# A change to a kernel

A Trainium2 kernel in Tile for eight cores. Each change is traced through the code before it is run; then its result is given, and at the end why.

## The inputs

From the reference program:

~~~python
kernel_name = 'mk_rec_standalone_d1_rec_r8_928428'
~~~

The reference program's inputs, by name, type and shape, before any split over the cores:

~~~text
r_strength: bfloat16 [512, 4, 4]
r_x: bfloat16 [512, 256]
L0_rec_er_W1: bfloat16 [256, 256]
L0_rec_er_b1: bfloat16 [256]
L0_rec_er_g1: bfloat16 [256]
L0_rec_er_be1: bfloat16 [256]
L0_rec_er_W2: bfloat16 [2048, 256]
L0_rec_er_b2: bfloat16 [2048]
L0_rec_ei_W1: bfloat16 [256, 256]
L0_rec_ei_b1: bfloat16 [256]
L0_rec_ei_g1: bfloat16 [256]
L0_rec_ei_be1: bfloat16 [256]
L0_rec_ei_W2: bfloat16 [2048, 256]
L0_rec_ei_b2: bfloat16 [2048]
L0_rec_Wq_r: bfloat16 [512, 512]
L0_rec_bq_r: bfloat16 [512]
L0_rec_Wq_i: bfloat16 [512, 512]
L0_rec_bq_i: bfloat16 [512]
L0_rec_Wk_r: bfloat16 [512, 512]
L0_rec_bk_r: bfloat16 [512]
L0_rec_Wk_i: bfloat16 [512, 512]
L0_rec_bk_i: bfloat16 [512]
L0_rec_Wv_r: bfloat16 [512, 512]
L0_rec_bv_r: bfloat16 [512]
L0_rec_Wv_i: bfloat16 [512, 512]
L0_rec_bv_i: bfloat16 [512]
L0_rec_Wo_r: bfloat16 [512, 512]
L0_rec_bo_r: bfloat16 [512]
L0_rec_Wo_i: bfloat16 [512, 512]
L0_rec_bo_i: bfloat16 [512]
L0_rec_int_Wr: bfloat16 [4, 512, 512]
L0_rec_int_Wi: bfloat16 [4, 512, 512]
L0_rec_meas_Mr: bfloat16 [512, 512]
L0_rec_meas_Mi: bfloat16 [512, 512]
L0_rec_post_W: bfloat16 [512, 512]
L0_rec_post_b: bfloat16 [512]
L0_rec_post_g: bfloat16 [512]
L0_rec_post_be: bfloat16 [512]
~~~

## The kernel

This version passes the check below.

~~~python
import numpy as np
import ml_dtypes
from concourse import mybir
AF = mybir.ActivationFunctionType
OP = mybir.AluOpType
AX = mybir.AxisListType
ET = mybir.EngineType
BF = mybir.dt.bfloat16
F32 = mybir.dt.float32
ALL = ("core_a", "core_b", "hbm")
P = "L0_rec_"
TINY = 2.0 ** -60
LNEXP = "natural_log_exp_and_others"
def input_shard_spec():
    return {"r_x": (ALL, None), "r_strength": (ALL, None, None)}
def _ap(t):
    return t[tuple(slice(None) for _ in t.shape)]
def _consts():
    c = np.zeros((128, 432), np.float32)
    p = np.arange(128)
    c[p, p] = 1.0
    for m in range(64):
        c[m + 64, 128 + m] = 1.0
        c[m, 128 + 64 + m] = -1.0
    c[p, 256 + p % 32] = 1.0
    c[p, 288 + p % 8] = 1.0
    c[p, 296 + p % 64] = 1.0
    c[p, 360 + p % 64] = -1.0
    c[:, 424:432] = np.where(p[:, None] % 8 == np.arange(8)[None], 0.0, -1e30)
    return c.astype(ml_dtypes.bfloat16)
def kernel(tc, ins, outs):
    with tc.manual_schedule(engines={ET.PE, ET.Activation, ET.DVE, ET.SP, ET.Pool}):
        _body(tc, ins, outs)
SEGS = ((0, 2, 256), (1, 4, 128), (3, 4, 128))
QS = ((0, 0, slice(0, 256, 2)), (0, 128, slice(256, 512, 2)), (1, 0, slice(1, 512, 4)), (2, 0, slice(3, 512, 4)))
def _body(tc, ins, outs):
    nc = tc.nc
    I = lambda n: _ap(ins[P + n])
    cdram = nc.inline_tensor(_consts(), "kconsts")
    with tc.sbuf_pool(name="w", bufs=1) as wp, tc.sbuf_pool(name="k", bufs=2) as kp, \
            tc.psum_pool(name="ps", bufs=8) as pp:
        def bank(dt=F32, n=512):
            return pp.tile([128, n], dt, name="bank", tag="bank")
        mm = nc.tensor.matmul
        V, A_, G = nc.vector, nc.scalar, nc.gpsimd
        rowt = wp.tile([1, 2, 256], BF, name="rowt")
        one1 = wp.tile([1, 64], BF, name="one1")
        V.memset(one1[:], 1.0)
        browA = wp.tile([128, 128], BF, name="browA")
        V.memset(browA[:], 0.0)
        zero = wp.tile([128, 512], BF, name="zero")
        V.memset(zero[:], 0.0)
        browB = wp.tile([128, 128], BF, name="browB")
        V.memset(browB[:], 0.0)
        cst = wp.tile([128, 432], BF, name="cst")
        ident = cst[:, 0:128]
        perm = cst[:, 128:256]
        msk = cst[:, 288:296]
        d64 = cst[:, 296:360]
        xn = wp.tile([64, 256], BF, name="xn")
        w1n = wp.tile([128, 2, 2, 256], BF, name="w1n")
        a128 = lambda n: I(n).rearrange("(a b) -> a b", b=128)
        a64 = lambda n: I(n).rearrange("(a b) -> a b", b=64)
        w2T = wp.tile([128, 2, 2, 2048], BF, name="w2T")
        w2n = wp.tile([128, 2, 16, 256], BF, name="w2n")
        G.dma_start(out=cst[:], in_=cdram[:, :])
        nc.sync.dma_start(out=xn[:], in_=_ap(ins["r_x"]))
        A_.dma_start(out=w1n[:, 0], in_=I("er_W1").rearrange("(c p) k -> p c k", p=128))
        nc.sync.dma_start(out=w1n[:, 1], in_=I("ei_W1").rearrange("(c p) k -> p c k", p=128))
        for r, t in enumerate(("er", "ei")):
            G.dma_start(out=rowt[:, r], in_=I(t + "_b1").unsqueeze(0))
        for r, t in enumerate(("er", "ei")):
            for g in range(4):
                nc.sync.dma_start(out=w2n[:, r, 4 * g:4 * g + 4],
                                  in_=I(t + "_W2")[512 * g:512 * g + 512].rearrange("(c p) k -> p c k", p=128))
        for r, t in enumerate(("er", "ei")):
            (A_ if r == 0 else G).dma_start(out=browA[2 * r:2 * r + 2, :], in_=a128(t + "_g1"))
            (A_ if r == 0 else G).dma_start(out=browA[4 + 2 * r:6 + 2 * r, :], in_=a128(t + "_be1"))
        for r, t in enumerate(("er", "ei")):
            (A_ if r == 0 else G).dma_start(out=browA[32 + 16 * r:48 + 16 * r, :], in_=a128(t + "_b2"))
        for o, nm in ((0, "bq"), (8, "bk")):
            for r, t in enumerate(("_r", "_i")):
                G.dma_start(out=browB[o:o + 8, 64 * r:64 * r + 64], in_=a64(nm + t))
        for r, t in enumerate(("_r", "_i")):
            G.dma_start(out=browB[16 + 4 * r:20 + 4 * r, :], in_=a128("bv" + t))
        A_.preload_act_table(AF.Gelu)
        st = wp.tile([128, 2, 4], BF, name="st")
        pbt = wp.tile([128, 3, 256], BF, name="pbt")
        BD = wp.tile([128, 8, 2, 128], BF, name="BD")
        def late_loads():
            for r, t in enumerate(("_r", "_i")):
                for o, nm in ((32, "bq"), (36, "bk")):
                    G.dma_start(out=browB[o + 2 * r:o + 2 * r + 2, :], in_=a128(nm + t)[0:2])
            for r, t in enumerate(("_r", "_i")):
                G.dma_start(out=browB[24 + 4 * r:28 + 4 * r, :], in_=a128("bo" + t))
            G.memset(BD[:], 0.0)
        def later_loads():
            for i in range(2):
                G.dma_start(out=st[64 * i:64 * i + 64],
                            in_=_ap(ins["r_strength"]).rearrange("b (s i) j -> i b s j", i=2)[i])
            for k, t in enumerate(("post_b", "post_g", "post_be")):
                for o in range(2):
                    G.dma_start(out=pbt[64 * o:64 * o + 64, k],
                                in_=I(t)[256 * o:256 * o + 256].unsqueeze(0).broadcast_to([64, 256]))
        wq = {}
        for nm in ("Wq", "Wk", "Wv", "Wo"):
            wq[nm] = wp.tile([128, 2, 4, 512], BF, name=nm)
            for r, t in enumerate(("_r", "_i")):
                nc.sync.dma_start_transpose(out=wq[nm][:, r], in_=I(nm + t))
        iw = []
        for s, (e0, es, w) in enumerate(SEGS):
            iw.append([wp.tile([128, 4, 4, w], BF, name=f"iw{s}{k}") for k in range(2)])
            for k, t in enumerate(("int_Wr", "int_Wi")):
                nc.sync.dma_start_transpose(out=iw[s][k][:].rearrange("p c n e -> p c (n e)"),
                                            in_=I(t).rearrange("n e k -> (n e) k")[e0::es])
        mw = wp.tile([128, 2, 4, 512], BF, name="mw")
        for r, t in enumerate(("meas_Mr", "meas_Mi")):
            nc.sync.dma_start_transpose(out=mw[:, r], in_=I(t))
        pw = wp.tile([128, 4, 512], BF, name="pw")
        nc.sync.dma_start_transpose(out=pw[:], in_=I("post_W"))
        onec = wp.tile([128, 1], BF, name="onec")
        V.memset(onec[:], 1.0)
        e8 = wp.tile([128, 1], F32, name="e8")
        V.memset(e8[:], 1e-8)
        l8 = wp.tile([128, 1], F32, name="l8")
        V.memset(l8[:], float(np.log(0.125)))
        nh = wp.tile([128, 1], F32, name="nh")
        V.memset(nh[:], -0.5)
        tny = wp.tile([128, 1], F32, name="tny")
        V.memset(tny[:], TINY)
        def warm(n, w=512):
            wb = bank()
            for _ in range(n):
                mm(wb[:, 0:w], lhsT=zero[:, 0:128], rhs=zero[:, 0:w], start=True, stop=True)
        def rsqrt_pool(out, in_, eps, sgn=None):
            t = kp.tile([128, 1], F32, name="rsq")
            if sgn is None:
                V.tensor_scalar(t[:], in_, eps, None, OP.add)
            else:
                V.tensor_scalar(t[:], in_, sgn, eps, OP.mult, OP.add)
            G.tensor_tensor(out, t[:], nh[:], OP.pow)
        warm(6)
        tb = bank(BF, 1024)
        for c in range(2):
            nc.tensor.transpose(tb[:, 64 * c:64 * c + 64], xn[:, 128 * c:128 * c + 128], ident[0:64, 0:64])
        xT = wp.tile([128, 2, 64], BF, name="xT")
        V.tensor_copy(xT[:].rearrange("p a b -> p (a b)"), tb[:, 0:128])
        w1T = wp.tile([128, 2, 2, 256], BF, name="w1T")
        for r in range(2):
            tw = bank(BF, 1024)
            for k in range(2):
                for c in range(2):
                    nc.tensor.transpose(tw[:, 256 * k + 128 * c:256 * k + 128 * c + 128],
                                        w1n[:, r, c, 128 * k:128 * k + 128], ident)
            V.tensor_copy(w1T[:, r].rearrange("p a b -> p (a b)"), tw[:, 0:512])
        def w2t(r, g, eng):
            tw = bank(BF, 1024)
            for k in range(2):
                for c in range(4):
                    nc.tensor.transpose(tw[:, 512 * k + 128 * c:512 * k + 128 * c + 128],
                                        w2n[:, r, 4 * g + c, 128 * k:128 * k + 128], ident)
            if eng is None:
                A_.copy(w2T[:, r, 0, 512 * g:512 * g + 512], tw[:, 0:512])
                V.tensor_copy(w2T[:, r, 1, 512 * g:512 * g + 512], tw[:, 512:1024])
            else:
                eng(w2T[:, r, :, 512 * g:512 * g + 512], tw[:].rearrange("p (k m) -> p k m", k=2))
        hp = bank()
        for r in range(2):
            mm(hp[64 * r:64 * r + 64, 0:256], lhsT=one1[:], rhs=rowt[:, r], start=True, stop=False)
        for r in range(2):
            for k in range(2):
                mm(hp[64 * r:64 * r + 64, 0:256], lhsT=xT[:, k, :], rhs=w1T[:, r, k, :], start=False, stop=(k == 1))
        bs = kp.tile([128, 6], F32, name="bs")
        mv = kp.tile([128, 2], F32, name="mv")
        V.bn_stats(bs[:], hp[:, 0:256])
        V.bn_aggr(mv[:], bs[:])
        rst = kp.tile([128, 1], F32, name="rst")
        rsqrt_pool(rst[:], mv[:, 1:2], 1e-5)
        late_loads()
        w2t(0, 0, A_.copy)
        w2t(0, 1, V.tensor_copy)
        bps = bank(BF, 1024)
        nc.tensor.transpose(bps[:, 0:128], browA[:], ident)
        bcA = wp.tile([128, 64], F32, name="bcA")
        xh = wp.tile([128, 256], BF, name="xh")
        V.tensor_scalar(xh[:], hp[:, 0:256], mv[:, 0:1], rst[:], OP.subtract, OP.mult)
        V.tensor_copy(bcA[:], bps[:, 0:64])
        w2t(0, 2, A_.copy)
        w2t(0, 3, V.tensor_copy)
        tp = bank(BF, 1024)
        for c in range(2):
            nc.tensor.transpose(tp[:, 128 * c:128 * c + 128], xh[:, 128 * c:128 * c + 128], ident)
        hT = wp.tile([128, 2, 2, 64], BF, name="hT")
        for r in range(2):
            for c in range(2):
                A_.activation(hT[:, r, c, :], tp[:, 128 * c + 64 * r:128 * c + 64 * r + 64], AF.Gelu,
                              bias=bcA[:, 4 + 2 * r + c:5 + 2 * r + c], scale=bcA[:, 2 * r + c:2 * r + c + 1])
        sT = wp.tile([128, 2, 4, 256], BF, name="sT")
        def sproj(r):
            sps = [bank(), bank()]
            vec = (r,)
            for hb in range(2):
                for cc in range(2):
                    if hb not in vec:
                        a = 32 + 16 * r + 2 * hb + cc
                        sel = ident[:, a:a + 13:4].unsqueeze(1).unsqueeze(3).broadcast_to([128, 8, 4, 8])
                        mm(sps[hb][:, 256 * cc:256 * cc + 256], lhsT=browA[:], rhs=sel, start=(cc == 0), stop=False,
                           skip_group_check=True)
            for n, hb in ((0, 0), (0, 1), (1, 0), (1, 1), (2, 0), (2, 1), (3, 0), (3, 1)):
                for cc in range(2):
                    o = sps[hb][:, 256 * cc:256 * cc + 256].rearrange("p (g n b) -> p n g b", g=8, n=4)[:, n]
                    m0 = n * 512 + (2 * hb + cc) * 128
                    for k in range(2):
                        mm(o, lhsT=w2T[:, r, k, m0:m0 + 128], rhs=hT[:, r, k, :],
                           start=(hb in vec and k == 0 and n == 0 and cc == 0), stop=(k == 1), skip_group_check=True)
                if r == 0 and (n, hb) == (1, 1):
                    w2t(1, 2, V.tensor_copy)
                if n == 3:
                    dst = sT[:, r, 2 * hb:2 * hb + 2, :]
                    if hb in vec:
                        for cc in range(2):
                            a = 32 + 16 * r + 2 * hb + cc
                            V.tensor_tensor(dst[:, cc].rearrange("p (g n b) -> p g n b", g=8, n=4),
                                            sps[hb][:, 256 * cc:256 * cc + 256].rearrange(
                                                "p (g n b) -> p g n b", g=8, n=4),
                                            bcA[:, a:a + 13:4].unsqueeze(1).unsqueeze(3).broadcast_to([128, 8, 4, 8]),
                                            OP.add)
                    else:
                        A_.copy(dst.rearrange("p a b -> p (a b)"), sps[hb][:])
        w2t(1, 0, V.tensor_copy)
        w2t(1, 1, A_.copy)
        sproj(0)
        w2t(1, 3, V.tensor_copy)
        sproj(1)
        bpb = bank(BF, 1024)
        nc.tensor.transpose(bpb[:, 0:128], browB[:], ident)
        bcB = wp.tile([128, 40], F32, name="bcB")
        V.tensor_copy(bcB[:], bpb[:, 0:40])
        S = wp.tile([128, 2, 2, 128], BF, name="S")
        avg = wp.tile([128, 2, 64], F32, name="avg")
        def build_s():
            G.tensor_tensor(S[:].rearrange("p a c (j b) -> p (a c j) b", b=64),
                            st[:].rearrange("p a j -> p (a j)").unsqueeze(2).broadcast_to([128, 8, 64]),
                            d64.unsqueeze(1).broadcast_to([128, 8, 64]), OP.mult)
            G.tensor_scalar(avg[:], d64.unsqueeze(1).broadcast_to([128, 2, 64]), 1.0 / 512, None, OP.mult)
        qT = wp.tile([128, 8, 256], BF, name="qT")
        qP = wp.tile([128, 8, 256], BF, name="qP")
        kT = wp.tile([128, 8, 256], BF, name="kT")
        vv = wp.tile([128, 2, 2, 512], BF, name="vv")
        def proj(nm, dst, bo, hp_, eng):
            ps = bank()
            for q in range(2):
                h = 2 * hp_ + q
                for k in range(4):
                    for r in range(2):
                        mm(ps[64 * r:64 * r + 64, 256 * q:256 * q + 256], lhsT=wq[nm][:, r, k, 64 * h:64 * h + 64],
                           rhs=sT[:, r, k, :], start=(k == 0), stop=(k == 3))
            if eng == 0:
                for q in range(2):
                    h = 2 * hp_ + q
                    A_.activation(dst[:, h, :], ps[:, 256 * q:256 * q + 256], AF.Identity, bias=bcB[:, bo + h:bo + h + 1])
            else:
                V.tensor_tensor(dst[:, 2 * hp_:2 * hp_ + 2, :], ps[:].rearrange("p (a b) -> p a b", a=2),
                                bcB[:, bo + 2 * hp_:bo + 2 * hp_ + 2].unsqueeze(2).broadcast_to([128, 2, 256]), OP.add)
            return ps
        def qturn(hs):
            V.tensor_copy(qP[0:64, hs, :], qT[64:128, hs, :])
            V.tensor_scalar(qP[64:128, hs, :], qT[0:64, hs, :], -1.0, None, OP.mult)
        def pair(nm, dst, r, b0, engs):
            ps = bank()
            for p in range(2):
                for k in range(4):
                    mm(ps[:, 256 * p:256 * p + 256], lhsT=wq[nm][:, r, k, 128 * p:128 * p + 128], rhs=sT[:, r, k, :],
                       start=(p == 0 and k == 0), stop=(k == 3), skip_group_check=True)
            b0 += 2 * r
            for o in range(2):
                sl = slice(64 * o, 64 * o + 64)
                if engs[o] == 0:
                    for p in range(2):
                        A_.activation(dst[64 * r:64 * r + 64, 2 * p + o, :], ps[sl, 256 * p:256 * p + 256], AF.Identity,
                                      bias=bcB[sl, b0 + p:b0 + p + 1])
                else:
                    V.tensor_tensor(dst[64 * r:64 * r + 64, o:4:2, :], ps[sl].rearrange("p (a b) -> p a b", a=2),
                                    bcB[sl, b0:b0 + 2].unsqueeze(2).broadcast_to([64, 2, 256]), OP.add)
        def scores(hc):
            sc = bank()
            mm(sc[:], lhsT=ident,
               rhs=cst[:, 424:432].unsqueeze(1).broadcast_to([128, 64, 8]), start=True, stop=False,
               skip_group_check=True)
            for a in range(2):
                lq = (qT, qP)[a]
                for hh in range(4):
                    h = 4 * hc + hh
                    for t in range(2):
                        c0 = 256 * a + 32 * (2 * hh + t)
                        for j in range(4):
                            g = 128 * t + 32 * j
                            mm(sc[32 * j:32 * j + 32, c0:c0 + 32],
                               lhsT=lq[:, h, g:g + 32], rhs=kT[:, h, g:g + 32], start=False, stop=True,
                               skip_group_check=True)
            return sc
        def softmax_ops(hc, sc):
            red = kp.tile([128, 64], F32, name="red")
            m2 = kp.tile([128, 32], F32, name="m2")
            mg = kp.tile([128, 8, 4], F32, name="mg")
            mx = kp.tile([128, 8], F32, name="mx")
            sm = kp.tile([128, 8], F32, name="sm")
            wt = kp.tile([128, 8, 4], BF, name="wt")
            we = kp.tile([128, 8, 32], BF, name="we")
            wT = kp.tile([128, 8, 32], BF, name="wT")
            def bd(j, eng):
                o = BD[32 * j:32 * j + 32, 4 * hc:4 * hc + 4, :, 32 * j:32 * j + 32].rearrange("p h t f -> p (h t) f")
                eng(o, wT[32 * j:32 * j + 32])
            return dict(
                red=lambda: V.tensor_reduce(red[:], sc[:].rearrange("p (g b) -> p g b", b=8), AX.X, OP.max),
                sq=lambda: V.tensor_tensor(red[:], red[:], red[:], OP.mult),
                m2=lambda: V.tensor_tensor(m2[:], red[:, 0:32], red[:, 32:64], OP.add),
                ln=lambda: A_.activation(m2[:], m2[:], AF.Ln, bias=e8[:]),
                mag=lambda: A_.activation(mg[:].rearrange("p a b -> p (a b)"), m2[:], AF.Exp, bias=l8[:], scale=0.5),
                mx=lambda: V.tensor_reduce(mx[:], mg[:], AX.X, OP.max),
                sub=lambda: V.tensor_tensor(mg[:], mg[:], mx[:].unsqueeze(2).broadcast_to([128, 8, 4]), OP.subtract),
                exp=lambda: A_.activation(mg[:], mg[:], AF.Exp),
                sum=lambda: V.tensor_reduce(sm[:], mg[:], AX.X, OP.add),
                rec=lambda: V.reciprocal(sm[:], sm[:]),
                wt=lambda: V.tensor_tensor(wt[:], mg[:], sm[:].unsqueeze(2).broadcast_to([128, 8, 4]), OP.mult),
                we=lambda: V.tensor_tensor(we[:].rearrange("p a (b c) -> p (a b) c", c=8),
                                           wt[:].rearrange("p a b -> p (a b)").unsqueeze(2).broadcast_to([128, 32, 8]),
                                           msk.unsqueeze(1).broadcast_to([128, 32, 8]), OP.mult),
                tr=lambda: V.transpose(wT[:].rearrange("p a b -> p (a b)"), we[:].rearrange("p a b -> p (a b)")),
                bd0=lambda: [bd(j, V.tensor_copy) for j in range(2)],
                bd1=lambda: [bd(j, V.tensor_copy) for j in range(2, 4)],
                bdx=lambda: [bd(j, e) for j, e in enumerate((V.tensor_copy, G.tensor_copy, V.tensor_copy, G.tensor_copy))],
                bdm=lambda: [bd(j, e) for j, e in enumerate((V.tensor_copy, V.tensor_copy, A_.copy, G.tensor_copy))],
            )
        def steps(ops, names):
            for n in names.split():
                ops[n]()
        def vproj(t, r, eng):
            ps = bank()
            for k in range(4):
                mm(ps[:], lhsT=sT[:, r, k, 128 * t:128 * t + 128], rhs=wq["Wv"][:, r, k, :], start=(k == 0), stop=(k == 3))
            (A_.copy if eng == 0 else V.tensor_copy)(vv[:, t, r, :], ps[:])
        oT = [wp.tile([128, 4, 256], BF, name=f"oT{r}") for r in range(2)]
        def attn_out(hc, r, obs):
            for cc in range(2):
                ob = obs[r, cc] = bank()
                for t in range(2):
                    for par in range(2):
                        h = 4 * hc + 2 * cc + par
                        mm(ob[64 * par:64 * par + 64, 128 * t:128 * t + 128],
                           lhsT=vv[:, t, r, 64 * h:64 * h + 64], rhs=BD[:, h, t, :], start=True, stop=True)
        def out_evac(hc, r, cc, ob, eng):
            b = bcB[:, 16 + 4 * r + 2 * hc + cc:17 + 4 * r + 2 * hc + cc]
            if eng == 0:
                A_.activation(oT[r][:, 2 * hc + cc, :], ob[:, 0:256], AF.Identity, bias=b)
            else:
                V.tensor_scalar(oT[r][:, 2 * hc + cc, :], ob[:, 0:256], b, None, OP.add)
        aT = [wp.tile([128, 4, 4, 2, 32], BF, name=f"aT{r}") for r in range(3)]
        wops = {}
        def wo(hc, r, ep):
            if hc == 0:
                wops[r, ep] = bank()
            ps = wops[r, ep]
            for e2 in range(2):
                ec = 2 * ep + e2
                o = ps[:, 256 * e2:256 * e2 + 256].rearrange("p (n g f) -> p g n f", n=4, g=8)
                for c in (2 * hc, 2 * hc + 1):
                    mm(o, lhsT=wq["Wo"][:, r, c, 128 * ec:128 * ec + 128], rhs=oT[r][:, c, :],
                       start=(c == 0 and e2 == 0), stop=(c == 3), skip_group_check=True)
            if hc == 1:
                b0 = 24 + 4 * r + 2 * ep
                dst = aT[r][:, 2 * ep:2 * ep + 2].rearrange("p e n t f -> p e (n t f)")
                if r == 1:
                    for e2 in range(2):
                        A_.activation(dst[:, e2], ps[:, 256 * e2:256 * e2 + 256], AF.Identity,
                                      bias=bcB[:, b0 + e2:b0 + e2 + 1])
                else:
                    V.tensor_tensor(dst, ps[:].rearrange("p (e f) -> p e f", e=2),
                                    bcB[:, b0:b0 + 2].unsqueeze(2).broadcast_to([128, 2, 256]), OP.add)
        def neg(ep):
            V.tensor_scalar(aT[2][:, 2 * ep:2 * ep + 2].rearrange("p e n t f -> p (e n t f)"),
                            aT[1][:, 2 * ep:2 * ep + 2].rearrange("p e n t f -> p (e n t f)"), -1.0, None, OP.mult)
        RI = [None] * 4
        def integ(q_, w):
            s, c0, _ = QS[q_]
            if RI[q_] is None:
                RI[q_] = bank()
            kq = [(k, q) for k in range(4) for q in range(2)]
            if q_ == 0:
                kq = [(k + 2 * g, q) for g in range(2) for q in (1, 0) for k in range(2)]
            for i, (k, q) in enumerate(kq):
                a = aT[((0, 2), (1, 0))[q][w]]
                for n in range(4):
                    h, f = 64 * (n % 2), 256 * q + 128 * (n // 2)
                    mm(RI[q_][h:h + 64, f:f + 128], lhsT=a[:, k, n].rearrange("p t f -> p (t f)"),
                       rhs=iw[s][w][:, k, n, c0:c0 + 128], start=(w == 0 and i == 0 and n < 2),
                       stop=(w == 1 and k == 3), skip_group_check=True)
        class Quarter:
            def __init__(self, i):
                self.i = i
                self.sq = wp.tile([128, 2, 256], BF, name=f"sqr{i}")
                self.rib = wp.tile([128, 2, 256], BF, name=f"rib{i}")
                self.m2 = wp.tile([128, 256], BF, name=f"mq{i}")
                self.lg = wp.tile([128, 256], F32, name=f"lg{i}")
                self.rv = wp.tile([128, 256], BF, name=f"rv{i}")
                self.z = wp.tile([128, 256], BF, name=f"z{i}")
                self.u = wp.tile([128, 2, 256], BF, name=f"u{i}")
                self.c = wp.tile([128, 2, 256], BF, name=f"c{i}")
            def sq3(self):
                A_.activation(self.sq[:].rearrange("p q f -> p (q f)"), RI[self.i][:], AF.Square)
                V.tensor_tensor(self.m2[:], self.sq[:, 0], self.sq[:, 1], OP.add)
                A_.copy(self.rib[:].rearrange("p q f -> p (q f)"), RI[self.i][:])
            def sqr(self, rib_act):
                A_.activation(self.sq[:].rearrange("p q f -> p (q f)"), RI[self.i][:], AF.Square)
                V.tensor_tensor(self.m2[:], self.sq[:, 0], self.sq[:, 1], OP.add)
                (A_.copy if rib_act else V.tensor_copy)(self.rib[:].rearrange("p q f -> p (q f)"), RI[self.i][:])
            def lnexp(self):
                G.tensor_scalar(self.z[:], self.m2[:], 0.0, None, OP.is_equal)
                A_.activation(self.lg[:], self.m2[:], AF.Ln, bias=tny[:])
                A_.activation(self.rv[:], self.lg[:], AF.Exp, scale=-0.5)
            def unit(self):
                V.tensor_tensor(self.u[:], self.rib[:], self.rv[:].unsqueeze(1).broadcast_to([128, 2, 256]), OP.mult)
            def mix_u(self):
                self.A = bank()
                av = self.A[:].rearrange("p (q d e) -> p q d e", q=2, d=2)
                for d in range(2):
                    for i in range(2):
                        mm(av[:, :, d], lhsT=S[:, i, d], rhs=self.u[:, :, 128 * i:128 * i + 128],
                           start=(d == 0 and i == 0), stop=(i == 1), skip_group_check=True)
            def mix_z(self, zsep=False):
                self.C = bank()
                for d in range(2):
                    for i in range(2):
                        mm(self.C[:, 128 * d:128 * d + 128], lhsT=S[:, i, d], rhs=self.z[:, 128 * i:128 * i + 128],
                           start=(d == 0 and i == 0), stop=(zsep and i == 1), skip_group_check=True)
            def vsum(self):
                V.tensor_tensor(self.rv[:], self.c[:, 0], self.c[:, 1], OP.add)
                V.tensor_tensor(self.rv[:], self.C[:, 0:256], self.rv[:], OP.add)
            def dots(self):
                V.tensor_tensor(self.c[:].rearrange("p q f -> p (q f)"), self.A[:],
                                self.u[:].rearrange("p q f -> p (q f)"), OP.mult)
            def mix_split(self):
                self.Ad = [bank(), bank()]
                self.Cd = [bank(), bank()]
                for d in range(2):
                    for i in range(2):
                        mm(self.Ad[d][:, 0:256].rearrange("p (q e) -> p q e", q=2), lhsT=S[:, i, d],
                           rhs=self.u[:, :, 128 * i:128 * i + 128], start=(i == 0), stop=(i == 1))
                for d in range(2):
                    for i in range(2):
                        mm(self.Cd[d][:, 0:128], lhsT=S[:, i, d], rhs=self.z[:, 128 * i:128 * i + 128],
                           start=(i == 0), stop=False, skip_group_check=True)
            def dots_split(self, d):
                f = slice(128 * d, 128 * d + 128)
                V.tensor_tensor(self.c[:, :, f], self.Ad[d][:, 0:256].rearrange("p (q e) -> p q e", q=2),
                                self.u[:, :, f], OP.mult)
            def dsum_split(self, d):
                f = slice(128 * d, 128 * d + 128)
                for q in range(2):
                    mm(self.Cd[d][:, 0:128], lhsT=ident, rhs=self.c[:, q, f], start=False, stop=(q == 1),
                       skip_group_check=True)
            def weigh_split(self, d):
                V.tensor_tensor(tq[:, d, :, QS[self.i][2]], self.rib[:, :, 128 * d:128 * d + 128],
                                self.Cd[d][:, 0:128].unsqueeze(1).broadcast_to([128, 2, 128]), OP.mult)
            def dsum(self):
                for q in range(2):
                    mm(self.C[:, 0:256], lhsT=ident, rhs=self.c[:, q], start=False, stop=(q == 1), skip_group_check=True)
            def ccopy(self):
                A_.copy(self.rv[:], self.C[:, 0:256])
            def weigh(self, eng, copied=False, qs=(0, 1)):
                out = tq[:, :, :, QS[self.i][2]].rearrange("p t q e -> p q t e")
                cv = (self.rv[:] if copied else self.C[:, 0:256]).rearrange("p (t e) -> p t e", t=2)
                for q in qs:
                    eng.tensor_tensor(out[:, q], self.rib[:, q].rearrange("p (t e) -> p t e", t=2), cv, OP.mult)
        tq = wp.tile([128, 2, 2, 512], BF, name="tq")
        def tail():
            sps = [bank(), bank()]
            s3 = wp.tile([128, 4, 3, 64], BF, name="s3")
            for cp in range(2):
                v = sps[cp][:, 0:256].rearrange("p (c k b) -> p c k b", c=2, k=2)
                for cc in range(2):
                    for q in range(2):
                        for i in range(2):
                            e = 128 * (2 * cp + cc)
                            mm(v[:, cc, q, :], lhsT=tq[:, i, q, e:e + 128], rhs=d64, start=(i == 0), stop=(i == 1))
                (V.tensor_copy if cp == 0 else A_.copy)(s3[:, 2 * cp:2 * cp + 2, 1:3], v)
            for cp in range(2):
                V.tensor_scalar(s3[:, 2 * cp:2 * cp + 2, 0], s3[:, 2 * cp:2 * cp + 2, 2], -1.0, None, OP.mult)
            warm(1)
            ssq = wp.tile([128, 4, 2, 64], BF, name="ssq")
            V.tensor_tensor(ssq[:], s3[:, :, 1:3], s3[:, :, 1:3], OP.mult)
            amp = wp.tile([128, 4, 64], BF, name="amp")
            po = bank()
            npb = bank()
            mps = [bank(), bank()]
            for op_ in range(2):
                mp = mps[op_]
                for w, k in ((0, 1), (1, 0)):
                    for d in range(4):
                        for o2 in range(2):
                            oc = 2 * op_ + o2
                            mm(mp[:, 128 * o2:128 * o2 + 128], lhsT=mw[:, w, d, 128 * oc:128 * oc + 128],
                               rhs=s3[:, d, k:k + 2].rearrange("p q b -> p (q b)"),
                               start=(w == 0 and d == 0 and o2 == 0), stop=(w == 1 and d == 3), skip_group_check=True)
            for d in range(4):
                for q in range(2):
                    for o in range(2):
                        mm(npb[64 * o:64 * o + 64, 0:1], lhsT=ssq[:, d, q, :], rhs=onec[:],
                           start=(d == 0 and q == 0), stop=(d == 3 and q == 1))
            msq = [kp.tile([128, 2, 2, 64], F32, name="msq") for _ in range(2)]
            ma = [kp.tile([128, 2, 64], F32, name="ma") for _ in range(2)]
            def msquare(op_):
                A_.activation(msq[op_][:].rearrange("p o q b -> p (o q b)"), mps[op_][:, 0:256], AF.Square)
                V.tensor_tensor(ma[op_][:], msq[op_][:, :, 0, :], msq[op_][:, :, 1, :], OP.add)
            def mroot(op_):
                A_.activation(amp[:, 2 * op_:2 * op_ + 2], ma[op_][:], AF.Exp, scale=0.5)
            msquare(0)
            A_.activation(ma[0][:], ma[0][:], AF.Ln, bias=tny[:])
            msquare(1)
            mroot(0)
            A_.activation(ma[1][:], ma[1][:], AF.Ln, bias=tny[:])
            mroot(1)
            A_.preload_act_table(AF.Gelu)
            rn = kp.tile([128, 1], F32, name="rn")
            rsqrt_pool(rn[:], npb[:, 0:1], 1e-8)
            am_ = bank()
            av_ = avg[:].rearrange("p a b -> p (a b)")
            for k in range(4):
                for o in range(2):
                    mm(po[64 * o:64 * o + 64, 0:256], lhsT=amp[:, k, :], rhs=pw[:, k, 256 * o:256 * o + 256],
                       start=(k == 0), stop=(k == 3))
            warm(2)
            y = kp.tile([128, 256], F32, name="y")
            sums = kp.tile([128, 2], F32, name="sums")
            V.scalar_tensor_tensor(y[:], po[:, 0:256], rn[:], pbt[:, 0, :], OP.mult, OP.add, accum_out=sums[:, 0:1])
            y2 = kp.tile([128, 256], F32, name="y2")
            V.scalar_tensor_tensor(y2[:], y[:], 1.0 / 512, y[:], OP.mult, OP.mult, accum_out=sums[:, 1:2])
            mm(am_[:, 0:1], lhsT=av_, rhs=sums[:, 0:1], start=True, stop=True)
            m2 = kp.tile([128, 1], F32, name="m2")
            A_.activation(m2[:], am_[:, 0:1], AF.Square)
            me = kp.tile([128, 1], F32, name="me")
            A_.mul(me[:], am_[:, 0:1], -1.0)
            oth = kp.tile([128, 1], F32, name="oth")
            for o in range(2):
                V.tensor_scalar(oth[64 * o:64 * o + 64], sums[64 - 64 * o:128 - 64 * o, 1:2], 1e-5, None, OP.add)
            nv = kp.tile([128, 1], F32, name="nv")
            V.scalar_tensor_tensor(nv[:], oth[:], sums[:, 1:2], m2[:], OP.add, OP.subtract)
            rs2 = kp.tile([128, 1], F32, name="rs2")
            G.tensor_tensor(rs2[:], nv[:], nh[:], OP.pow)
            V.scalar_tensor_tensor(y[:], y[:], me[:], pbt[:, 1, :], OP.add, OP.mult)
            V.scalar_tensor_tensor(y[:], y[:], rs2[:], pbt[:, 2, :], OP.mult, OP.add)
            return y
        pair("Wq", qT, 0, 32, (0, 0))
        later_loads()
        build_s()
        pair("Wq", qT, 1, 32, (0, 1))
        qturn(slice(0, 4))
        proj("Wq", qT, 0, 2, 0)
        proj("Wq", qT, 0, 3, 1)
        qturn(slice(4, 8))
        pair("Wk", kT, 0, 36, (0, 1))
        pair("Wk", kT, 1, 36, (0, 1))
        A_.preload_act_table_set(LNEXP)
        proj("Wk", kT, 8, 2, 1)
        sc0 = scores(0)
        s0 = softmax_ops(0, sc0)
        steps(s0, "red sq m2 ln mag")
        proj("Wk", kT, 8, 3, 1)
        steps(s0, "mx sub exp")
        vproj(0, 1, 0)
        sc1 = scores(1)
        s1 = softmax_ops(1, sc1)
        steps(s0, "sum rec")
        steps(s1, "red")
        steps(s0, "wt")
        steps(s1, "sq m2")
        steps(s0, "we tr bdx")
        vproj(1, 1, 0)
        steps(s1, "ln mag")
        vproj(0, 0, 0)
        steps(s1, "mx sub exp")
        vproj(1, 0, 0)
        steps(s1, "sum rec wt")
        ob0 = {}
        attn_out(0, 1, ob0)
        out_evac(0, 1, 0, ob0[1, 0], 0)
        out_evac(0, 1, 1, ob0[1, 1], 1)
        warm(1)
        attn_out(0, 0, ob0)
        steps(s1, "we tr bdm")
        wo(0, 1, 0)
        out_evac(0, 0, 0, ob0[0, 0], 0)
        wo(0, 1, 1)
        out_evac(0, 0, 1, ob0[0, 1], 1)
        ob1 = {}
        for r in (1, 0):
            attn_out(1, r, ob1)
            for cc in range(2):
                out_evac(1, r, cc, ob1[r, cc], cc)
        wo(0, 0, 0)
        wo(0, 0, 1)
        wo(1, 1, 0)
        wo(1, 0, 0)
        wo(1, 1, 1)
        wo(1, 0, 1)
        neg(0)
        neg(1)
        Q = [Quarter(i) for i in range(4)]
        integ(0, 0)
        integ(0, 1)
        Q[0].sqr(False)
        Q[0].lnexp()
        Q[0].unit()
        integ(1, 0)
        integ(1, 1)
        Q[1].sqr(False)
        Q[1].lnexp()
        integ(2, 0)
        Q[1].unit()
        integ(2, 1)
        Q[0].mix_u()
        Q[0].mix_z(True)
        Q[0].dots()
        Q[2].sqr(True)
        Q[2].lnexp()
        Q[0].vsum()
        Q[0].weigh(G, True)
        integ(3, 0)
        integ(3, 1)
        Q[2].unit()
        Q[1].mix_u()
        Q[2].mix_u()
        Q[1].mix_z()
        Q[2].mix_z()
        Q[3].sq3()
        Q[1].dots()
        Q[3].lnexp()
        Q[2].dots()
        warm(1, 128)
        Q[1].dsum()
        Q[1].ccopy()
        Q[1].weigh(G, True)
        Q[2].dsum()
        Q[2].ccopy()
        Q[3].unit()
        Q[3].mix_split()
        Q[2].weigh(G, True, qs=(1,))
        Q[3].dots_split(0)
        Q[3].dots_split(1)
        Q[2].weigh(V, qs=(0,))
        warm(1, 128)
        Q[3].dsum_split(0)
        Q[3].dsum_split(1)
        warm(2)
        Q[3].weigh_split(0)
        Q[3].weigh_split(1)
        yo = wp.tile([128, 256], BF, name="yo")
        every = wp.tile([128, 8, 256], BF, name="every")
        ov = _ap(outs[0]).rearrange("(r b) (o f) -> o b r f", r=8, o=2)
        parts = [slice(32 * i, 32 * i + 32) for i in range(4)]
        with tc.collective(replica_groups=[list(range(8))], shared_outs=[every[p] for p in parts], sems=len(parts)) as cc:
            y = tail()
            A_.activation(yo[:], y[:], AF.Gelu)
            for i, p in enumerate(parts):
                cc.remote_dma_broadcast_einops(every[p], yo[p], remote_sem=cc.sems[i], repeat="R p f -> S p R f")
            for i, p in enumerate(parts):
                cc.wait_inc(cc.sems[i], 16, acquire=[every[p]])
        for i, p in enumerate(parts):
            (nc.sync if i % 2 == 0 else A_).dma_start(out=ov[p.start // 64, p.start % 64:p.start % 64 + p.stop - p.start],
                                                      in_=every[p])
~~~

## The check

Each version is built for the chip and then run in the instruction-level simulator with its race detector on. The run must end, and the outputs must be finite and agree with the reference within bounds. A version can fail by a data race, a semaphore race, a deadlock, NaN or inf, wrong values, a read of memory that it has not written, or a refusal by the build. The simulator fills memory that was never written with NaN and refuses most reads of bytes that still belong to an earlier tile. Tile gives a tile its slot at its first write; tiles of one tag take their slots in the order in which the code first writes them, while other ready work may be reordered; a deadlock over slots is found when the kernel is built.

## Change 1, to the kernel above

~~~diff
--- before.py
+++ after.py
@@ -37,7 +37,7 @@
     nc = tc.nc
     I = lambda n: _ap(ins[P + n])
     cdram = nc.inline_tensor(_consts(), "kconsts")
-    with tc.sbuf_pool(name="w", bufs=1) as wp, tc.sbuf_pool(name="k", bufs=2) as kp, \
+    with tc.sbuf_pool(name="w", bufs=1) as wp, tc.sbuf_pool(name="k", bufs=1) as kp, \
             tc.psum_pool(name="ps", bufs=8) as pp:
         def bank(dt=F32, n=512):
             return pp.tile([128, n], dt, name="bank", tag="bank")
@@ -300,14 +300,14 @@
                                skip_group_check=True)
             return sc
         def softmax_ops(hc, sc):
-            red = kp.tile([128, 64], F32, name="red")
-            m2 = kp.tile([128, 32], F32, name="m2")
-            mg = kp.tile([128, 8, 4], F32, name="mg")
-            mx = kp.tile([128, 8], F32, name="mx")
-            sm = kp.tile([128, 8], F32, name="sm")
-            wt = kp.tile([128, 8, 4], BF, name="wt")
-            we = kp.tile([128, 8, 32], BF, name="we")
-            wT = kp.tile([128, 8, 32], BF, name="wT")
+            red = kp.tile([128, 64], F32, name=f"red{hc}")
+            m2 = kp.tile([128, 32], F32, name=f"m2{hc}")
+            mg = kp.tile([128, 8, 4], F32, name=f"mg{hc}")
+            mx = kp.tile([128, 8], F32, name=f"mx{hc}")
+            sm = kp.tile([128, 8], F32, name=f"sm{hc}")
+            wt = kp.tile([128, 8, 4], BF, name=f"wt{hc}")
+            we = kp.tile([128, 8, 32], BF, name=f"we{hc}")
+            wT = kp.tile([128, 8, 32], BF, name=f"wT{hc}")
             def bd(j, eng):
                 o = BD[32 * j:32 * j + 32, 4 * hc:4 * hc + 4, :, 32 * j:32 * j + 32].rearrange("p h t f -> p (h t) f")
                 eng(o, wT[32 * j:32 * j + 32])
@@ -414,8 +414,9 @@
                 A_.activation(self.sq[:].rearrange("p q f -> p (q f)"), RI[self.i][:], AF.Square)
                 V.tensor_tensor(self.m2[:], self.sq[:, 0], self.sq[:, 1], OP.add)
                 (A_.copy if rib_act else V.tensor_copy)(self.rib[:].rearrange("p q f -> p (q f)"), RI[self.i][:])
+            def isz(self):
+                G.tensor_scalar(self.z[:], self.m2[:], 0.0, None, OP.is_equal)
             def lnexp(self):
-                G.tensor_scalar(self.z[:], self.m2[:], 0.0, None, OP.is_equal)
                 A_.activation(self.lg[:], self.m2[:], AF.Ln, bias=tny[:])
                 A_.activation(self.rv[:], self.lg[:], AF.Exp, scale=-0.5)
             def unit(self):
@@ -476,14 +477,16 @@
         def tail():
             sps = [bank(), bank()]
             s3 = wp.tile([128, 4, 3, 64], BF, name="s3")
+            sv = [p[:, 0:256].rearrange("p (c k b) -> p c k b", c=2, k=2) for p in sps]
+            for i in range(2):
+                for cp in range(2):
+                    for cc in range(2):
+                        for q in range(2):
+                            e = 128 * (2 * cp + cc)
+                            mm(sv[cp][:, cc, q, :], lhsT=tq[:, i, q, e:e + 128], rhs=d64,
+                               start=(i == 0 and cc == 0 and q == 0), stop=(i == 1), skip_group_check=True)
             for cp in range(2):
-                v = sps[cp][:, 0:256].rearrange("p (c k b) -> p c k b", c=2, k=2)
-                for cc in range(2):
-                    for q in range(2):
-                        for i in range(2):
-                            e = 128 * (2 * cp + cc)
-                            mm(v[:, cc, q, :], lhsT=tq[:, i, q, e:e + 128], rhs=d64, start=(i == 0), stop=(i == 1))
-                (V.tensor_copy if cp == 0 else A_.copy)(s3[:, 2 * cp:2 * cp + 2, 1:3], v)
+                (V.tensor_copy if cp == 0 else A_.copy)(s3[:, 2 * cp:2 * cp + 2, 1:3], sv[cp])
             for cp in range(2):
                 V.tensor_scalar(s3[:, 2 * cp:2 * cp + 2, 0], s3[:, 2 * cp:2 * cp + 2, 2], -1.0, None, OP.mult)
             warm(1)
@@ -492,34 +495,38 @@
             amp = wp.tile([128, 4, 64], BF, name="amp")
             po = bank()
             npb = bank()
-            mps = [bank(), bank()]
-            for op_ in range(2):
-                mp = mps[op_]
+            ocs = ((0, 1), (2,), (3,))
+            mps = [bank() for _ in ocs]
+            for g, oc_ in enumerate(ocs):
                 for w, k in ((0, 1), (1, 0)):
                     for d in range(4):
-                        for o2 in range(2):
-                            oc = 2 * op_ + o2
-                            mm(mp[:, 128 * o2:128 * o2 + 128], lhsT=mw[:, w, d, 128 * oc:128 * oc + 128],
+                        for x, oc in enumerate(oc_):
+                            mm(mps[g][:, 128 * x:128 * x + 128], lhsT=mw[:, w, d, 128 * oc:128 * oc + 128],
                                rhs=s3[:, d, k:k + 2].rearrange("p q b -> p (q b)"),
-                               start=(w == 0 and d == 0 and o2 == 0), stop=(w == 1 and d == 3), skip_group_check=True)
+                               start=(w == 0 and d == 0 and x == 0), stop=(w == 1 and d == 3), skip_group_check=True)
             for d in range(4):
                 for q in range(2):
                     for o in range(2):
                         mm(npb[64 * o:64 * o + 64, 0:1], lhsT=ssq[:, d, q, :], rhs=onec[:],
                            start=(d == 0 and q == 0), stop=(d == 3 and q == 1))
-            msq = [kp.tile([128, 2, 2, 64], F32, name="msq") for _ in range(2)]
-            ma = [kp.tile([128, 2, 64], F32, name="ma") for _ in range(2)]
-            def msquare(op_):
-                A_.activation(msq[op_][:].rearrange("p o q b -> p (o q b)"), mps[op_][:, 0:256], AF.Square)
-                V.tensor_tensor(ma[op_][:], msq[op_][:, :, 0, :], msq[op_][:, :, 1, :], OP.add)
-            def mroot(op_):
-                A_.activation(amp[:, 2 * op_:2 * op_ + 2], ma[op_][:], AF.Exp, scale=0.5)
+            msq = [kp.tile([128, len(o), 2, 64], F32, name=f"msq{g}") for g, o in enumerate(ocs)]
+            ma = [kp.tile([128, len(o), 64], F32, name=f"ma{g}") for g, o in enumerate(ocs)]
+            def msquare(g):
+                A_.activation(msq[g][:].rearrange("p o q b -> p (o q b)"), mps[g][:, 0:128 * len(ocs[g])], AF.Square)
+                V.tensor_tensor(ma[g][:], msq[g][:, :, 0, :], msq[g][:, :, 1, :], OP.add)
+            def mlog(g):
+                A_.activation(ma[g][:], ma[g][:], AF.Ln, bias=tny[:])
+            def mroot(g):
+                A_.activation(amp[:, ocs[g][0]:ocs[g][-1] + 1], ma[g][:], AF.Exp, scale=0.5)
             msquare(0)
-            A_.activation(ma[0][:], ma[0][:], AF.Ln, bias=tny[:])
             msquare(1)
+            mlog(0)
+            msquare(2)
+            mlog(1)
             mroot(0)
-            A_.activation(ma[1][:], ma[1][:], AF.Ln, bias=tny[:])
+            mlog(2)
             mroot(1)
+            mroot(2)
             A_.preload_act_table(AF.Gelu)
             rn = kp.tile([128, 1], F32, name="rn")
             rsqrt_pool(rn[:], npb[:, 0:1], 1e-8)
@@ -547,9 +554,11 @@
             V.scalar_tensor_tensor(nv[:], oth[:], sums[:, 1:2], m2[:], OP.add, OP.subtract)
             rs2 = kp.tile([128, 1], F32, name="rs2")
             G.tensor_tensor(rs2[:], nv[:], nh[:], OP.pow)
-            V.scalar_tensor_tensor(y[:], y[:], me[:], pbt[:, 1, :], OP.add, OP.mult)
-            V.scalar_tensor_tensor(y[:], y[:], rs2[:], pbt[:, 2, :], OP.mult, OP.add)
-            return y
+            yg = kp.tile([128, 256], BF, name="yg")
+            V.scalar_tensor_tensor(yg[:], y[:], me[:], pbt[:, 1, :], OP.add, OP.mult)
+            yf = kp.tile([128, 256], BF, name="yf")
+            V.scalar_tensor_tensor(yf[:], yg[:], rs2[:], pbt[:, 2, :], OP.mult, OP.add)
+            return yf
         pair("Wq", qT, 0, 32, (0, 0))
         later_loads()
         build_s()
@@ -562,32 +571,37 @@
         pair("Wk", kT, 1, 36, (0, 1))
         A_.preload_act_table_set(LNEXP)
         proj("Wk", kT, 8, 2, 1)
-        sc0 = scores(0)
-        s0 = softmax_ops(0, sc0)
+        proj("Wk", kT, 8, 3, 1)
+        s0 = softmax_ops(0, scores(0))
+        s1 = softmax_ops(1, scores(1))
         steps(s0, "red sq m2 ln mag")
-        proj("Wk", kT, 8, 3, 1)
-        steps(s0, "mx sub exp")
         vproj(0, 1, 0)
-        sc1 = scores(1)
-        s1 = softmax_ops(1, sc1)
-        steps(s0, "sum rec")
-        steps(s1, "red")
-        steps(s0, "wt")
-        steps(s1, "sq m2")
-        steps(s0, "we tr bdx")
+        steps(s1, "red sq")
+        steps(s0, "mx")
+        steps(s1, "m2")
+        steps(s0, "sub")
+        steps(s1, "ln")
+        steps(s0, "exp")
+        steps(s1, "mag")
         vproj(1, 1, 0)
-        steps(s1, "ln mag")
+        steps(s0, "sum")
+        steps(s1, "mx")
+        steps(s0, "rec")
+        steps(s1, "sub exp")
+        steps(s0, "wt we")
         vproj(0, 0, 0)
-        steps(s1, "mx sub exp")
+        steps(s1, "sum")
+        steps(s0, "tr")
+        steps(s1, "rec")
+        steps(s0, "bdx")
         vproj(1, 0, 0)
-        steps(s1, "sum rec wt")
+        steps(s1, "wt we")
         ob0 = {}
         attn_out(0, 1, ob0)
         out_evac(0, 1, 0, ob0[1, 0], 0)
         out_evac(0, 1, 1, ob0[1, 1], 1)
-        warm(1)
         attn_out(0, 0, ob0)
-        steps(s1, "we tr bdm")
+        steps(s1, "tr bdm")
         wo(0, 1, 0)
         out_evac(0, 0, 0, ob0[0, 0], 0)
         wo(0, 1, 1)
@@ -609,11 +623,13 @@
         integ(0, 0)
         integ(0, 1)
         Q[0].sqr(False)
+        Q[0].isz()
         Q[0].lnexp()
         Q[0].unit()
         integ(1, 0)
         integ(1, 1)
         Q[1].sqr(False)
+        Q[1].isz()
         Q[1].lnexp()
         integ(2, 0)
         Q[1].unit()
@@ -622,36 +638,37 @@
         Q[0].mix_z(True)
         Q[0].dots()
         Q[2].sqr(True)
+        Q[2].isz()
         Q[2].lnexp()
         Q[0].vsum()
         Q[0].weigh(G, True)
         integ(3, 0)
+        Q[1].mix_u()
+        Q[1].mix_z(True)
+        Q[2].unit()
+        Q[1].dots()
+        Q[1].vsum()
+        Q[1].weigh(G, True)
         integ(3, 1)
-        Q[2].unit()
-        Q[1].mix_u()
         Q[2].mix_u()
-        Q[1].mix_z()
         Q[2].mix_z()
+        warm(1)
         Q[3].sq3()
-        Q[1].dots()
+        Q[2].dots()
         Q[3].lnexp()
-        Q[2].dots()
-        warm(1, 128)
-        Q[1].dsum()
-        Q[1].ccopy()
-        Q[1].weigh(G, True)
+        Q[3].isz()
         Q[2].dsum()
         Q[2].ccopy()
+        Q[2].weigh(G, True)
+        warm(1)
         Q[3].unit()
         Q[3].mix_split()
-        Q[2].weigh(G, True, qs=(1,))
         Q[3].dots_split(0)
         Q[3].dots_split(1)
-        Q[2].weigh(V, qs=(0,))
         warm(1, 128)
         Q[3].dsum_split(0)
         Q[3].dsum_split(1)
-        warm(2)
+        warm(1)
         Q[3].weigh_split(0)
         Q[3].weigh_split(1)
         yo = wp.tile([128, 256], BF, name="yo")
~~~

### Trace

1. The diff, hunk by hunk.
   - Pool `kp`: `bufs` goes from 2 to 1.
   - `softmax_ops`: eight tiles get names carrying `hc` (`red0`, `red1`, and so on).
   - `Quarter`: the `z` write leaves `lnexp` for a new `isz`, on Pool.
   - `tail`, first part: the `sps` matmuls loop over `i` outermost, with one `start` per bank, and the copies to `s3` follow both banks.
   - `tail`, middle: `mps` becomes three banks for `ocs = ((0, 1), (2,), (3,))`; `msq`, `ma`, `mlog` and `mroot` are per group.
   - `tail`, end: new bf16 tiles `yg` and `yf`; `yf` is returned.
   - Attention: `proj("Wk", kT, 8, 3, 1)` and `scores(1)` move up, the softmax steps interleave, and one `warm` goes.
   - Quarters: `isz` calls are added, Q1 uses `mix_z(True)` and `vsum`, Q2 weighs both halves on Pool, and warms change.

2. `kp` with one slot per tag: which tags are taken twice? If the tag followed the Python variable, `red` of s0 and s1 would share one slot. The code writes all red, sq of s1 before s0 is done with its `mg`, so sharing `mg` could deadlock. The one-slot pool `wp` settles how tags form: `iw.append([wp.tile([128, 4, 4, w], BF, name=f"iw{s}{k}") ...])` makes six tiles, all read later in `integ`. They can be live together only if `name` sets the tag. So `mg0` and `mg1` are separate slots.
   - Remaining `kp` names: `bs`, `mv`, `rst`, `rn`, `y`, `sums`, `y2`, `m2`, `me`, `oth`, `nv`, `rs2`, `yg`, `yf` occur once each.
   - `m2` in `tail` does not meet `m20` or `m21`. `msq0..2` and `ma0..2` are distinct.
   - `rsq` is taken twice, in the early norm and in `tail`. Its first tile is last read by `G.tensor_tensor(out, t[:], nh[:], OP.pow)` early on, so the second finds it freed.

3. Space: the second slots of `y` and `y2` (1024 bytes each) go and `yg`, `yf` add 512 each. `msq` was 2 x 1024 and is 1024 + 512 + 512. Softmax tiles keep two copies. The total falls.

4. Softmax order. For s0 the calls give `red sq m2 ln mag`, `mx`, `sub`, `exp`, `sum`, `rec`, `wt we`, `tr`, `bdx`. For s1: `red sq`, `m2`, `ln`, `mag`, `mx`, `sub exp`, `sum`, `rec`, `wt we`, `tr bdm`. Neither chain lost or swapped a step. `attn_out(0, 1, ob0)` reads `BD` heads 0-3 after `bdx`, and `attn_out(1, r, ob1)` reads heads 4-7 after `bdm`. Both hold.

5. Do the earlier scores read unwritten `kT`? `scores(1)` reads heads 4..7: `proj(..., 2, 1)` writes 4 and 5, `proj(..., 3, 1)` writes 6 and 7, and both now come before `scores(0)`. `qP` for heads 4..7 comes from `qturn(slice(4, 8))`, earlier still. The four `vproj` calls (0,1), (1,1), (0,0), (1,0) all remain ahead of their `attn_out`.

6. Banks there: sc0 and sc1 are live together, plus one `vproj` bank at a time, each drained by `A_.copy`. sc0 ends at s0 `red`, sc1 at s1 `red`, before `vproj(1, 1, 0)`. That stays well under eight. The dropped `warm(1)` wrote a bank nobody read.

7. `isz`: does each quarter's `z` get written before its matmul? Q0, Q1 and Q2 call `isz` right after `sqr`, which writes `m2`. Q3 calls it after `lnexp`; `lnexp` only reads `m2` and writes `lg` and `rv`, so `m2` is intact. `Q[3].mix_split()` comes later. Pool order: Q1's weigh, Q3's `isz`, Q2's weigh; none waits for a later Pool instruction. All its operands are SBUF.

8. Q1's new path. `mix_z(True)` makes `stop=(zsep and i == 1)` true, closing the group without `dsum`. `dots` fills `c` from `A` and `u`. `vsum` writes `rv` from the two halves of `c`, then `V.tensor_tensor(self.rv[:], self.C[:, 0:256], self.rv[:], OP.add)`: one PSUM input, as the Trainium skill (PSUM page) permits on VectorE. The earlier `rv` was consumed by `Q[1].unit()`. `weigh(G, True)` picks `self.rv`, so Pool does not touch PSUM. The mathematics equals the former identity matmuls apart from a bf16 rounding of the sum, and that route is already used for Q0.

9. Q2: `dsum` follows `mix_z()`, which left the group open; `warm(1)` between them starts a different bank. `ccopy` puts C into `rv`, then Pool weighs both q. Q2 writes columns `slice(1, 512, 4)` of `tq` and Q3 writes `slice(3, 512, 4)`, with no shared bytes.

10. Interleaving in `RI[3]`: `integ(3, 0)` starts two partition halves with `w == 0 and i == 0 and n < 2`; Q1's matmuls go to other banks; `integ(3, 1)` adds with `start` false. Partial sums survive. Live banks: RI3, A1, C1, then RI3, A2, C2 and a warm. In `mix_split` four banks are opened; A2 ended at `dots`, C2 at `ccopy`. No slot cycle.

11. `sps` accumulation: does a single `start` per bank keep the sums? Bank cp=0: at i=0, cc=0, q=0 the bits of the whole bank clear on all four quadrants. The other three column blocks at i=0 meet clear bits and overwrite. At i=1 all four add. This is the idiom given on the Trainium skill's PSUM page for groups in disjoint columns. Bank cp=1 is alike. The copies of `sv[cp]` come after all i=1 matmuls, and all `tq` columns are written by then: quarters 0 and 1 even, 2 and 3 odd.

12. `mps`: group 0 covers columns 0:256 with one start at x=0; groups 1 and 2 cover 0:128, each with its own start. The loop gives w=0 with k=1 and w=1 with k=0, d=0..3, as before. `msquare(1)` reads `0:128` into `[128, 1, 2, 64]`, 128 elements on both sides. `mroot` writes `amp` 0:2, 2:3, 3:4: all four chunks that `po` reads. Every `mlog(g)` follows `msquare(g)` and precedes `mroot(g)`. Functions stay Square, Ln, Exp before the Gelu preload.

13. Tail banks: sps (2) end at the copies; warm, three mps, npb, po and am_ make at most seven together. No write needs a slot held by a later reader.

14. `yg` and `yf`: shapes [128, 256], scalars `me` and `rs2` are fp32 [128, 1], `pbt` bf16. No `accum_out` on these two, so no low-precision accumulation. Two bf16 roundings cost roughly 0.4% relative, and the result goes through Gelu into bf16 `yo` anyway. `A_.activation(yo[:], y[:], AF.Gelu)` reads `yf` through the rebound `y`.

15. Weighing: no place lost a producer, slot or accumulation start. The riskiest new access is the reordered `sps` accumulation, closed by `start=(i == 0 and cc == 0 and q == 0)`; the `kp` single slot is closed by the `hc` names. The small remaining doubt is rounding in `yg`. The forecast is a pass.

Verdict before the run: it passes the check (chance of passing: 91 in 100).

### Result

The version passed the check.

## Why change 1 passed

A near version deadlocked:

~~~text
concourse.bass_interp.DeadlockException: Deadlock detected!
Tile mg_703 (needed by I-727, InstActivation from kernel.py::319) is waiting for a slot of tag 'mg' (without tag= or offset=, a tile's tag is its name) of pool 'k' (bufs=1); all of that tag's slots are held by mg_629.
If the tiles on a line above must be live at the same time, raise bufs= for their tag or give some of them another tag.
Core 0, ins I-733, InstTensorCopy from kernel.py::342 deadlocked waiting for instruction I-727, InstActivation from kernel.py::319 to start in instruction I-733
[cut]
~~~

From that version to this one:

~~~diff
--- before.py
+++ after.py
@@ -301,12 +301,12 @@
             return sc
         def softmax_ops(hc, sc):
-            red = kp.tile([128, 64], F32, name="red")
-            m2 = kp.tile([128, 32], F32, name="m2")
-            mg = kp.tile([128, 8, 4], F32, name="mg")
-            mx = kp.tile([128, 8], F32, name="mx")
-            sm = kp.tile([128, 8], F32, name="sm")
-            wt = kp.tile([128, 8, 4], BF, name="wt")
-            we = kp.tile([128, 8, 32], BF, name="we")
-            wT = kp.tile([128, 8, 32], BF, name="wT")
+            red = kp.tile([128, 64], F32, name=f"red{hc}")
+            m2 = kp.tile([128, 32], F32, name=f"m2{hc}")
+            mg = kp.tile([128, 8, 4], F32, name=f"mg{hc}")
+            mx = kp.tile([128, 8], F32, name=f"mx{hc}")
+            sm = kp.tile([128, 8], F32, name=f"sm{hc}")
+            wt = kp.tile([128, 8, 4], BF, name=f"wt{hc}")
+            we = kp.tile([128, 8, 32], BF, name=f"we{hc}")
+            wT = kp.tile([128, 8, 32], BF, name=f"wT{hc}")
             def bd(j, eng):
                 o = BD[32 * j:32 * j + 32, 4 * hc:4 * hc + 4, :, 32 * j:32 * j + 32].rearrange("p h t f -> p (h t) f")
~~~

The place most likely to break is `mg` in `softmax_ops`. The change cuts pool `kp` to `bufs=1` and interleaves the two halves, so `steps(s1, "mag")` writes the second half's `mg` while the first half's is still needed: `steps(s0, "sum")` and `steps(s0, "wt we")` come later.

The line that keeps it right is `name=f"mg{hc}"`. The message states the rule: without `tag=` or `offset=`, a tile's tag is its name. `mg0` and `mg1` therefore have a slot each.

The near version differs only in those eight names. There I-727, an Activation that counting printed lines places at `mag`, waits for `mg_703`'s slot, held by `mg_629`. The release needs `s0`'s `wt`. On the Vector queue `wt` stands behind `s1`'s `mx` and `sub`, and `mx` reads what `s1`'s `mag` would write. That closes the cycle. It is likely the one met, as the printed lines of the message name the slot but not the Vector instructions. I-733, likely a `vproj` copy, is queued behind I-727.

By the code's order the other seven names would have survived sharing, since each first-half tile's last reader precedes the second half's first write. The printed lines of the message name `mg` alone.

In the kernel before the change, `bufs=2` gave `mg` two slots.

On a chip. No chip run of this version is shown, and a pass in the simulator leaves that open.

The trace in hindsight. Step 2 decided it: it named `mg` as the tile whose sharing could deadlock and closed it with the `hc` names. Its inference that `name` sets the tag, drawn from the `iw` tiles, is confirmed by the message.

Step 2 is false where it gives the cause as "all red, sq of s1 before s0 is done with its `mg`": neither touches `mg`. The write that collides is `s1`'s `mag`, and the cycle closes through `s1`'s `mx` ahead of `s0`'s `wt`.

Step 6 is false in "one `vproj` bank at a time": no printed line makes a `vproj` wait for the previous copy, so up to four may be live; with sc0 and sc1 that is six of eight.

Step 10's list of live banks is short in the same way. `Q[2].mix_u()` waits for `Q[2].unit()`, which on the Vector queue precedes `Q[1].dots()`, so A1 and C1 may still be live beside RI3, A2, C2 and the warm: again six of eight, so its finding of no slot cycle stands.

The pass settles step 14's rounding doubt for the check.

To carry over. When a pool drops to one slot and two uses of a helper are interleaved, check for each tag whether the second use's first write comes before the first use's last reader, and whether that reader queues behind something that needs the write.
